# A change to a kernel

A Trainium2 kernel in Tile. Each change is traced through the code before it is run; then its result is given, and at the end why.

## The inputs

From the reference program:

~~~python
kernel_name = 'mk_adaln_attn_ffn_d1_seqx_r4_c9ca4f'
~~~

The reference program's inputs, by name, type and shape:

~~~text
x: float32 [4, 512, 512]
fside_BxSxS_0: float32 [4, 512, 512]
cond_512: float32 [4, 128]
L0_cond_w: float32 [512]
L0_cond_u: float32 [512]
L0_attn_ln1_g: float32 [512]
L0_attn_ln1_b: float32 [512]
L0_attn_ln2_g: float32 [512]
L0_attn_ln2_b: float32 [512]
L0_attn_tm_w: float32 [512]
L0_attn_tm_u: float32 [512]
L0_attn_tm_mu_r: float32 [512]
L0_attn_tm_mu_k: float32 [512]
L0_attn_tm_mu_v: float32 [512]
L0_attn_tm_Wr: float32 [512, 512]
L0_attn_tm_Wk: float32 [512, 512]
L0_attn_tm_Wv: float32 [512, 512]
L0_attn_tm_Wout: float32 [512, 512]
L0_attn_cm_mu_r: float32 [512]
L0_attn_cm_mu_k: float32 [512]
L0_attn_cm_Wr: float32 [512, 512]
L0_attn_cm_Wk: float32 [512, 512]
L0_attn_cm_Wv: float32 [512, 512]
L0_cond2_w: float32 [512]
L0_cond2_u: float32 [512]
L0_ffn_gate_w: float32 [32, 512]
L0_ffn_gate_bias: float32 [32]
L0_ffn_fc1_w: float32 [256, 512]
L0_ffn_fc2_w: float32 [512, 256]
L0_ffn_w1: float32 [32, 256, 256]
L0_ffn_w2: float32 [32, 256, 256]
L0_ffn_shared_up_w: float32 [1024, 512]
L0_ffn_shared_down_w: float32 [512, 1024]
~~~

## The kernel

This version passes the check below. Parts that the changes do not touch are left out, as marked.

~~~python
import math
from contextlib import ExitStack
import concourse.bass as bass
import concourse.tile as tile
from concourse import mybir
from concourse._compat import with_exitstack
from concourse.masks import make_identity, make_upper_triangular
F32 = mybir.dt.float32
AF = mybir.ActivationFunctionType
ALU = mybir.AluOpType
AX = mybir.AxisListType
P = 128
B = 4
T = 512
C = 512
NC = C // P
E = 32
G = 4
EG = E // G
NT = T // P
BIG = 3.0e38
K = 8
NI = B * NT
ROWS = B * T
REGION = ROWS + P
PAIRS = 80
MIXED = 16
WIDTH = 256 + E + 1
SUMS = 4
EXP30 = math.exp(30.0)
UNIT = NC * T
VECS = [
    "L0_cond_w", "L0_cond_u", "L0_cond2_w", "L0_cond2_u",
    "L0_attn_ln1_g", "L0_attn_ln1_b", "L0_attn_ln2_g", "L0_attn_ln2_b", "L0_attn_tm_u",
    "L0_attn_tm_mu_r", "L0_attn_tm_mu_k", "L0_attn_tm_mu_v", "L0_attn_cm_mu_r", "L0_attn_cm_mu_k",
]
@with_exitstack
def model_kernel(ctx: ExitStack, tc: tile.TileContext, a: dict, out: bass.AP):
    nc = tc.nc
    const = ctx.enter_context(tc.tile_pool(name="const", bufs=1))
    keep = ctx.enter_context(tc.tile_pool(name="keep", bufs=1))
    dram = ctx.enter_context(tc.tile_pool(name="dram", bufs=1, space=bass.MemoryType.DRAM))
    big = keep.tile([P, 16 * UNIT], F32, tag="big", name="big")
    def views(first, n, count):
        o = first * UNIT
        return [big[:, o + i * n : o + (i + 1) * n] for i in range(count)]
    class Ring:
        def __init__(self, all_views):
            self.all, self.i = all_views, -1
        def __call__(self):
            self.i += 1
            return self.all[self.i % len(self.all)]
    def chunked(v, n=NC):
        return v.rearrange("p (c t) -> p c t", c=n)
    done = [None]
    def product(dst, lhs, rhs, n):
        for k in range(n):
            done[0] = nc.tensor.matmul(dst, lhsT=lhs(k), rhs=rhs(k), start=(k == 0), stop=(k == n - 1))
    ab = ctx.enter_context(ExitStack())
    psum = ab.enter_context(tc.tile_pool(name="psum", bufs=4, space=bass.MemoryType.PSUM))
    cpool = ab.enter_context(tc.tile_pool(name="cpool", bufs=1))
    bp = ab.enter_context(tc.tile_pool(name="bpool", bufs=1))
    def acc_tile():
        return psum.tile([P, 2, T], F32, tag="ps", name="ps")
    used = 0
    def ring(n, count, chunks=None):
        nonlocal used
        vs = [big[:, used + i * n : used + (i + 1) * n] for i in range(count)]
        used += n * count
        return Ring([chunked(v, chunks) for v in vs] if chunks else vs)
    y_ring = ring(UNIT, 3, NC)
    w_ring = ring(UNIT, 3, NC)
    m_ring = ring(UNIT, 3, NC)
    d_ring = ring(UNIT, 2, NC)
    g_ring = ring(UNIT, 1, NC)
    r_ring = ring(2 * T, 2, 2)
    h_ring = ring(UNIT, 1, NC)
    z_ring = ring(UNIT, 1, NC)
    z_ring.all.append(cpool.tile([P, NC, T], F32, tag="z", name="z"))
    step_rings = {"fnum": ring(T, 2), "euv": ring(T, 1)}
    assert used <= 16 * UNIT
    lat_ring = Ring([cpool.tile([P, NT, WIDTH], F32, tag=f"lat{i}", name="lat") for i in range(2)])
    side = cpool.tile([P, 10 * T], F32, tag="side", name="side")
# ... lines 84 to 87 left out
    step_rings["k"].all += ring(T, 1).all
    assert used <= 16 * UNIT
    zero = z_ring.all[0].rearrange("p c t -> p (c t)")
    z_again = {0: y_ring.all[1], 1: y_ring.all[2], 2: y_ring.all[1]}
    sh_own = bp.tile([P, NC, T], F32, tag="sh", name="sh")
    shs = [[sh_own, chunked(views(13, UNIT, 1)[0])], [sh_own, chunked(side[:, :UNIT])]]
    halves_at = [views(9, 2 * T, 4), views(9, 2 * T, 1) + [side[:, UNIT + i * 2 * T : UNIT + (i + 1) * 2 * T] for i in range(3)]]
    bases = [[[chunked(v, 2) for v in vs[:2]], [chunked(v, 2) for v in vs[2:]]] for vs in halves_at]
    ET = mybir.EngineType
    written = ctx.enter_context(ExitStack())
    written.enter_context(tc.manual_schedule(engines={ET.PE, ET.SP, ET.DVE, ET.Activation}))
    first_k = step_rings["k"]()
    nc.sync.dma_start(first_k, a["side"][0, 0])
    vec = const.tile([P, len(VECS) * NC], F32, tag="vec", name="vec")
    nc.sync.dma_start(vec, a["vecs"])
    temb = const.tile([B, P], F32, tag="temb", name="temb")
    nc.sync.dma_start(temb, a["cond"])
    first_y = y_ring()
    for h in range(2):
        nc.sync.dma_start(
            first_y[:, 2 * h : 2 * h + 2, :], a["x"][0, 2 * h : 2 * h + 2].rearrange("c p t -> p c t")
        )
    ones = const.tile([P, P], F32, tag="ones", name="ones")
    nc.vector.memset(ones, 1.0)
    ident = const.tile([P, P], F32, tag="ident", name="ident")
    make_identity(nc, ident)
    def exps():
        nc.scalar.preload_act_table_set("natural_log_exp_and_others")
    exps()
    def col(name, c):
        i = VECS.index(name) * NC + c
        return vec[:, i : i + 1]
    def cols(name):
        i = VECS.index(name) * NC
        return vec[:, i : i + NC]
    ews = {}
    for cond in ("L0_cond", "L0_cond2"):
        ew = ews[cond] = const.tile([P, NC], F32, tag=cond + "ew", name="ew")
        nc.scalar.activation(ew, cols(cond + "_w"), AF.Exp)
        nc.scalar.activation(ew, ew, AF.Exp, scale=-1.0)
    tm_ub = const.tile([P, NC], F32, tag="tm_ub", name="tm_ub")
    nc.gpsimd.tensor_scalar(tm_ub, cols("L0_attn_tm_u"), math.log(1e8), None, ALU.add)
    own_g, prior_g, own_b = {}, {}, {}
    for which, mus in (("ln1", ("tm_mu_k", "tm_mu_v", "tm_mu_r")), ("ln2", ("cm_mu_k", "cm_mu_r"))):
        for mu in mus:
            own_g[mu] = const.tile([P, NC], F32, tag=mu + "g", name="own_g")
            prior_g[mu] = const.tile([P, NC], F32, tag=mu + "p", name="prior_g")
            own_b[mu] = const.tile([P, NC], F32, tag=mu + "b", name="own_b")
            m, g, b = (cols("L0_attn_" + n) for n in (mu, which + "_g", which + "_b"))
            nc.gpsimd.tensor_tensor(own_g[mu], m, g, ALU.mult)
            nc.gpsimd.tensor_tensor(own_b[mu], m, b, ALU.mult)
            nc.gpsimd.tensor_scalar(prior_g[mu], m, -1.0, 1.0, ALU.mult, ALU.add)
            nc.gpsimd.tensor_tensor(prior_g[mu], prior_g[mu], g, ALU.mult)
    def time_factor():
        tsum = const.tile([B, 1], F32, tag="tsum", name="tsum")
        nc.vector.tensor_reduce(tsum, temb, axis=AX.X, op=ALU.add)
        diagonal = const.tile([B, B], F32, tag="diagonal", name="diagonal")
        nc.vector.tensor_scalar(diagonal, ident[:B, :B], tsum, None, ALU.mult)
        ps = acc_tile()
        nc.tensor.matmul(ps[:, 0, :B], lhsT=ones[:B, :], rhs=diagonal, start=True, stop=True)
        tf = const.tile([P, B], F32, tag="tf", name="tf")
        nc.scalar.activation(tf, ps[:, 0, :B], AF.Sigmoid)
        tf_decay = const.tile([P, B], F32, tag="tf_decay", name="tf_decay")
        nc.vector.tensor_scalar(tf_decay, tf, 0.5, 0.5, ALU.mult, ALU.add)
        for cond, ew in ews.items():
            dec = decays[cond] = const.tile([P, B, NC], F32, tag=cond + "decay", name="decay")
# ... lines 154 to 156 left out
            rests[cond] = const.tile([P, B, NC], F32, tag=cond + "rest", name="rest")
            less = const.tile([P, B, NC], F32, tag=cond + "less", name="less")
# ... lines 159 to 162 left out
    tf_neg = const.tile([P, B], F32, tag="tf_neg", name="tf_neg")
    eps = const.tile([P, 1], F32, tag="eps", name="eps")
    nc.vector.memset(eps, 1e-5)
    mean_w = const.tile([P, P], F32, tag="mean_w", name="mean_w")
    nc.vector.memset(mean_w, 1.0 / C)
    tiny = const.tile([P, 1], F32, tag="tiny", name="tiny")
    nc.vector.memset(tiny, 1e-30)
    before = const.tile([P, P], F32, tag="before", name="before")
    make_upper_triangular(nc, before, 1.0, diag=False)
    upto = const.tile([E, E], F32, tag="upto", name="upto")
    make_upper_triangular(nc, upto, 1.0, diag=True)
    lower = const.tile([P, G, G], F32, tag="lower", name="lower")
    nc.vector.memset(lower, 0.0)
    for g in range(1, G):
        nc.vector.memset(lower[:, g, 0:g], 1.0)
    def numbers(tag, p, n, step, base=0, pool=const):
        t = pool.tile([p, n], F32, tag=tag, name=tag)
        nc.gpsimd.iota(t, [[step, n]], base=base, channel_multiplier=0, allow_small_or_imprecise_dtypes=True)
        return t
    region = numbers("region", P, E, REGION, 1)
    token = const.tile([P, NI], F32, tag="token", name="token")
    nc.gpsimd.iota(token, [[P, NI]], base=0, channel_multiplier=1, allow_small_or_imprecise_dtypes=True)
    seen = const.tile([P, E], F32, tag="seen", name="seen")
    nc.vector.memset(seen, 0.0)
    x_dram = dram.tile([E * REGION + 3 * P, WIDTH], F32, tag="x_dram", name="x_dram")
    sum_dram = [dram.tile([ROWS + P, 256], F32, tag=f"sum{i}", name=f"sum{i}") for i in range(SUMS)]
    z_dram = [dram.tile([NC, P, T], F32, tag=f"z{b}", name=f"z{b}") for b in range(B)]
    base_dram = [dram.tile([NC, P, T], F32, tag=f"base{b}", name=f"base{b}") for b in range(B)]
    ekx_dram = [dram.tile([NC, P, 2, T], F32, tag=f"ekx{b}", name=f"ekx{b}") for b in range(B)]
    def wkv(b, cond, dst, first):
        summed = first and b == 0
        def tmp(tag):
            return step_rings[tag]()
        def load(c):
            if first and b == c == 0:
                return first_k
            k = tmp("k")
            nc.sync.dma_start(k, a["side"][b, c])
            if first:
                return k
            ekx = tmp("ekx").rearrange("p (i t) -> p i t", i=2)
            nc.sync.dma_start(ekx, ekx_dram[b][c])
            return k, ekx
        def chunk(c):
            if first:
                return ahead.pop(0), tmp("ekx").rearrange("p (i t) -> p i t", i=2)
            return ahead.pop(0)
        def exp_k(k, ekx):
            if first:
                nc.scalar.activation(ekx[:, 1, :], k, AF.Exp)
        def exp_u(c, k):
            eu = tmp("eu")
            nc.scalar.activation(eu, k, AF.Exp, bias=col(cond + "_u", c))
            return eu
        def finish():
            c, den, num, inv = behind.pop()
            nc.vector.tensor_tensor(den, den, inv, ALU.mult)
            nc.vector.scalar_tensor_tensor(num, inv, 1e8, num, ALU.min, ALU.mult)
            nc.vector.scalar_tensor_tensor(dst[:, c, :], den, -2.0, num, ALU.add, ALU.mult)
        depth = 2 if first else 1
        ahead, behind = [load(c) for c in range(depth)], []
        yield
# ... lines 225 to 227 left out
        if summed:
            time_factor()
        nc.scalar.activation(dst, dst, AF.Sigmoid)
        exps()
        yield
        for c in range(NC):
            decb = decays[cond][:, b, c : c + 1].to_broadcast([P, T])
            if c + depth < NC:
                ahead.append(load(c + depth))
            ek, ekv = ekx[:, 0, :], ekx[:, 1, :]
            if first:
                nc.vector.tensor_scalar(ek, ekv, EXP30, None, ALU.min)
                nc.vector.scalar_tensor_tensor(ekv, ekv, EXP30, k, ALU.min, ALU.mult)
                nc.sync.dma_start(ekx_dram[b][c], ekx)
            den, num = tmp("fden"), tmp("fnum")
            for f, data in ((den, ek), (num, ekv)):
# ... lines 244 to 261 left out
            if summed:
                ps = acc_tile()[:, 0, :]
                nc.tensor.matmul(ps, lhsT=ident, rhs=euv, start=True, stop=False)
                nc.tensor.matmul(ps, lhsT=ident, rhs=num, start=False, stop=True)
            else:
                ps = num
                nc.vector.tensor_tensor(num, num, euv, ALU.add)
            nc.vector.scalar_tensor_tensor(num, ps, tf_neg[:, b : b + 1], dst[:, c, :], ALU.mult, ALU.mult)
            behind.append((c, den, num, inv))
            if c + 1 < NC:
                k, ekx = next_k, next_ekx
# ... lines 273 to 277 left out
    def first_wkv(b):
        y = ys[b] = y_ring() if b else first_y
        if b:
            nc.sync.dma_start(y, a["x"][b].rearrange("c p t -> p c t"))
        yield from wkv(b, "L0_cond", y, True)
    def second_wkv(b):
        z = zs[b] = z_ring()
        nc.gpsimd.dma_start(z, base_dram[b][:, :, :].rearrange("c p t -> p c t"))
        yield from wkv(b, "L0_cond2", z, False)
        if b + 1 < B:
            nc.gpsimd.dma_start(z_dram[b][:, :, :].rearrange("c p t -> p c t"), z)
        yield
    halves = [slice(0, NC // 2), slice(NC // 2, NC)]
    def over(v):
        return v.unsqueeze(1).to_broadcast([P, NC // 2, T])
    def layernorm(src, which, *mus, lone=False):
        sq = h_ring()
        def add_up(dst, v):
            nc.vector.tensor_tensor(dst, v[:, halves[0], :], v[:, halves[1], :], ALU.add)
            nc.vector.tensor_tensor(dst[:, 0, :], dst[:, 0, :], dst[:, 1, :], ALU.add)
        def mean(i, v, n):
            product(ps[:, i, :], lambda k: mean_w, lambda k: v[:, k, :], n)
        if not lone:
            add_up(sq[:, halves[0], :], src)
            yield
        ps = acc_tile()
        mean(0, *((src, NC) if lone else (sq, 1)))
        yield
        xc = d_ring()
        for s in halves:
            nc.vector.tensor_tensor(xc[:, s, :], src[:, s, :], over(ps[:, 0, :]), ALU.subtract)
            nc.scalar.activation(sq[:, s, :], xc[:, s, :], AF.Square)
        if not lone:
            yield
            add_up(sq[:, halves[0], :], sq)
        mean(1, sq, NC if lone else 1)
        yield
        rstd = cpool.tile([P, T], F32, tag="rstd", name="rstd")
# ... lines 316 to 320 left out
        nc.vector.scalar_tensor_tensor(rstd, step, 1.5, rstd, ALU.add, ALU.mult)
        for s in halves:
            nc.vector.tensor_tensor(xc[:, s, :], xc[:, s, :], over(rstd), ALU.mult)
        yield
        ms = []
        for mu in mus:
            m = m_ring()
            nc.scalar.copy(m[:, :, 0], own_b[mu])
            for c in range(NC):
                nc.scalar.activation(
# ... lines 331 to 335 left out
                )
            ms.append(m)
            yield
        return ms
# ... lines 340 to 344 left out
    def load_weights():
        name = next(coming, None)
        if name:
            here.append((name, w_ring()))
            nc.sync.dma_start(here[-1][1], a[name])
    def dense(name, m):
        while len(here) < 3:
# ... lines 352 to 357 left out
        got = []
        for s in halves:
            ps = acc_tile()
            for k in range(NC):
                for i in range(2):
# ... lines 363 to 366 left out
                    )
            got.append((s, ps))
            yield
        return got
# ... lines 371 to 374 left out
        for s, ps in (yield from dense("tm_Wk", mk)):
# ... lines 376 to 380 left out
        for s, ps in (yield from dense("tm_Wv", mv)):
            nc.vector.tensor_tensor(g[:, s, :], g[:, s, :], ps, ALU.mult)
        yield
        for s, ps in (yield from dense("tm_Wr", mr)):
# ... lines 385 to 389 left out
        for s, ps in (yield from dense("tm_Wout", g)):
# ... lines 391 to 394 left out
    def add_to_base(b, v):
        nc.gpsimd.dma_start(base_dram[b][:, :, :].rearrange("c p t -> p c t"), v, accum_op=ALU.add)
# ... lines 397 to 399 left out
        for s, ps in (yield from dense("cm_Wr", mr)):
# ... lines 401 to 404 left out
        for s, ps in (yield from dense("cm_Wk", mk)):
# ... lines 406 to 408 left out
        for s, ps in (yield from dense("cm_Wv", k2)):
# ... lines 410 to 413 left out
    fg = bp.tile([P, NC, 256 + E], F32, tag="fg", name="fg")
    gate_b = const.tile([P, E], F32, tag="gate_b", name="gate_b")
    def load_router():
        nc.sync.dma_start(fg[:, :, :256], a["fc1"])
        nc.sync.dma_start(fg[:, :, 256:], a["gate_w"])
        nc.sync.dma_start(gate_b, a["gate_b"].to_broadcast([P, E]))
    def small(tag, shape, dtype=F32, bufs=1):
        return bp.tile([P, *shape], dtype, tag=tag, name=tag, bufs=bufs)
    def route(b):
# ... lines 423 to 425 left out
        for t in range(0, NT, 2):
# ... lines 427 to 430 left out
            nc.scalar.activation(score[:, t : t + 2, :], ps[:, :, 256 : 256 + E], AF.Sigmoid)
            nc.scalar.copy(lats[:, t : t + 2, :256], ps[:, :, :256])
        sb = small("sb", [NT * G, EG])
        nc.vector.tensor_tensor(
# ... lines 435 to 443 left out
        )
        other = gs.unsqueeze(2).to_broadcast([P, NT, G, G])
        own = gs.unsqueeze(3).to_broadcast([P, NT, G, G])
        ahead = small("ahead", [NT, G, G])
        equal = small("equal", [NT, G, G])
        nc.vector.tensor_tensor(ahead, other, own, ALU.is_gt)
        nc.vector.tensor_tensor(equal, other, own, ALU.is_equal)
        nc.vector.tensor_tensor(
            equal, equal, lower.unsqueeze(1).to_broadcast([P, NT, G, G]), ALU.mult
# ... lines 453 to 458 left out
        on = small("on", [NT * G])
# ... lines 460 to 475 left out
        prior = small("prior", [NT, E])
        for t in range(NT):
            last = seen if t == 0 else prior[:, t - 1, :]
            nc.vector.tensor_copy(prior[:, t, :], seen) if t == 0 else nc.vector.tensor_tensor(
                prior[:, t, :], last, mask[:, t - 1, :], ALU.add
            )
# ... lines 482 to 491 left out
        ps = acc_tile()
        flat = ps[:, 0, : NT * E]
        nc.tensor.matmul(
            flat, lhsT=before, rhs=mask.rearrange("p t e -> p (t e)"), start=True, stop=False
        )
        nc.tensor.matmul(
            flat, lhsT=ones, rhs=prior.rearrange("p t e -> p (t e)"), start=False, stop=True
        )
        rows = small("rows", [NT, E])
        nc.vector.tensor_tensor(
            rows, flat.rearrange("p (t e) -> p t e", t=NT),
            region.unsqueeze(1).to_broadcast([P, NT, E]), ALU.add,
        )
        nc.vector.tensor_tensor(rows, rows, mask, ALU.mult)
        eight = small("eight", [NT, K])
        for t in range(NT):
            nc.vector.max(out=eight[:, t, :], in_=rows[:, t, :])
        index = small("index", [NT * K], mybir.dt.uint32, bufs=2)
        nc.vector.tensor_scalar(index, eight.rearrange("p t k -> p (t k)"), -1.0, None, ALU.add)
        yield
        for t in range(NT):
            i = b * NT + t
            s = nc.gpsimd.tensor_copy(lats[:, t, 256 + E : 257 + E], token[:, i : i + 1])
            tc.add_manual_dep(
                s.ins, done[0].ins.name,
                mybir.DependencyInfo(mybir.DependencyClass.Sync, mybir.DependencyReason.DATA),
                reason="a tile's scatters at a time",
            )
            for k in range(K):
                i = t * K + k
                s = nc.gpsimd.indirect_dma_start(
                    out=x_dram[:, :],
                    out_offset=bass.IndirectOffsetOnAxis(ap=index[:, i : i + 1], axis=0),
                    in_=lats[:, t, :],
                    in_offset=None,
                    bounds_check=E * REGION - 1,
                )
                tc.declare_no_dep(s.ins, group="scatter", reason="no two write one row")
                tc.add_to_no_dep_group("scatter", s.ins)
            yield
    pieces = iter([(n, q, i) for g in range(2) for q in range(2) for n in ("up", "down") for i in range(2)])
    sw_here = []
    def shared_ahead():
        while len(sw_here) < 3:
            piece = next(pieces, None)
            if piece is None:
                break
            n, q, i = piece
            w = bp.tile([P, NC, 2 * P], F32, tag="sw", name="sw", bufs=3)
            nc.sync.dma_start(w, a[n][q][:, :, i * 2 * P : (i + 1) * 2 * P])
            sw_here.append(w)
    def shared_weights():
        shared_ahead()
        return sw_here.pop(0)
    def shared(g):
        rows = (2 * g, 2 * g + 1)
        z = []
        for b in rows:
            if b + 1 < B:
                z.append(z_again[b])
                nc.sync.dma_start(z[-1], z_dram[b][:, :, :].rearrange("c p t -> p c t"))
            else:
                z.append(zs[b])
        shared_ahead()
        yield
        sh, base = shs[g], bases[g]
        stores = []
        def store():
            for i, j in stores:
                engine = nc.scalar if g and j else nc.sync
                engine.dma_start(base_dram[rows[i]][halves[j]].rearrange("c p t -> p c t"), base[i][j])
            stores.clear()
        for q in range(2):
            for s in halves:
                w = shared_weights()
                for i in range(2):
# ... lines 568 to 572 left out
                yield
            for j, s in enumerate(halves):
                w = shared_weights()
                if q == 0:
                    for i in range(2):
                        nc.sync.dma_start(base[i][j], base_dram[rows[i]][s].rearrange("c p t -> p c t"))
                for i in range(2):
                    ps = acc_tile()
                    for f in range(2):
                        product(ps[:, f, :], lambda k: w[:, k, f * P : (f + 1) * P], lambda k: sh[i][:, k, :], NC)
                    nc.vector.tensor_tensor(base[i][j], base[i][j], ps, ALU.add)
                store()
                if q == 1:
                    stores += [(0, j), (1, j)]
                yield
        store()
    def load_experts(unit):
        v = big[:, unit * UNIT : (unit + 1) * UNIT].rearrange("p (e w n) -> p e w n", e=2, w=2)
        for i, n in enumerate(("w1", "w2")):
            nc.sync.dma_start(v[:, :, i, :], a[n][2 * unit : 2 * unit + 2].rearrange("e p k c -> p e (k c)"))
    def clear_tails():
        zeros = bp.tile([P, WIDTH], F32, tag="zeros", name="zeros")
        nc.vector.memset(zeros, 0.0)
        nc.gpsimd.iota(
            zeros[:, 256 + E : 257 + E], [[0, 1]], base=ROWS, channel_multiplier=1,
            allow_small_or_imprecise_dtypes=True,
        )
        for i in range(3):
            if i < 2:
                spare = x_dram[E * REGION : E * REGION + 2 * P, :].rearrange("(p j) n -> j p n", j=2)[i]
            else:
                spare = x_dram[E * REGION + 2 * P :, :]
            s = nc.gpsimd.dma_start(spare, zeros)
            tc.declare_no_dep(s.ins, group="scatter", reason="no two write one row")
            tc.add_to_no_dep_group("scatter", s.ins)
        yield
        ps = acc_tile()
        nc.tensor.matmul(ps[:1, 0, :E], lhsT=ones[:, 0:1], rhs=seen, start=True, stop=True)
        tail = bp.tile([1, E], F32, tag="tail", name="tail")
        nc.vector.tensor_tensor(tail, ps[:1, 0, :E], region[:1, :], ALU.add)
        ends = bp.tile([1, E], mybir.dt.int32, tag="ends", name="ends")
        nc.vector.tensor_scalar(ends, tail, -1.0, None, ALU.add)
        yield
        for e in range(E):
            _, (row,) = nc.values_load_multi_w_load_instructions(
                ends[0:1, e : e + 1], engines=[mybir.EngineType.SP], min_val=0, max_val=E * REGION,
                skip_runtime_bounds_check_because="a region has room for every row and a slot's tail",
            )
            s = nc.sync.dma_start(x_dram[bass.ds(row, P), :], zeros)
            tc.declare_no_dep(s.ins, group="scatter", reason="no two write one row but with zeros")
            tc.add_to_no_dep_group("scatter", s.ins)
            if e % 4 == 3:
                yield
    def slot_table():
        single_no = numbers("single_no", E, 2 * MIXED, 1, pool=bp)
        pair_no = numbers("pair_no", E, PAIRS, 1, pool=bp)
        pair_row = numbers("pair_row", 1, PAIRS, 2 * P, pool=bp)
        full = numbers("full", E, ROWS // P, P, pool=bp)
        evens = numbers("evens", E, MIXED, 2, pool=bp)
        ps = acc_tile()
        nc.tensor.matmul(ps[:E, 0, 0:1], lhsT=seen, rhs=ones[:, 0:1], start=True, stop=True)
        count = bp.tile([E, 1], F32, tag="count", name="count")
        nc.vector.tensor_copy(count, ps[:E, 0, 0:1])
        filled = bp.tile([E, ROWS // P], F32, tag="filled", name="filled")
        nc.vector.tensor_scalar(filled, full, count, None, ALU.is_lt)
        kinds = bp.tile([E, 2], F32, tag="kinds", name="kinds")
        halves_of = filled.rearrange("e (n i) -> e i n", i=2)
        tiles = bp.tile([E, 2], F32, tag="tiles", name="tiles")
# ... lines 641 to 643 left out
        room = bp.tile([E, 1], F32, tag="room", name="room")
        nc.vector.tensor_scalar(room, kinds[:, 1:2], -2.0 * P, float(REGION), ALU.mult, ALU.add)
        behind = bp.tile([E, 1], F32, tag="behind", name="behind")
        nc.vector.tensor_scalar(behind, kinds[:, 1:2], 2.0 * P, None, ALU.mult)
        yield
        ps = acc_tile()
        nc.tensor.matmul(ps[:E, 0, 0:2], lhsT=upto, rhs=kinds, start=True, stop=True)
        nc.tensor.matmul(ps[:E, 1, 0:1], lhsT=ones[:E, :E], rhs=kinds[:, 0:1], start=True, stop=True)
        end = bp.tile([E, 3], F32, tag="end", name="end")
        nc.vector.tensor_copy(end[:, 0:2], ps[:E, 0, 0:2])
        nc.vector.tensor_copy(end[:, 2:3], ps[:E, 1, 0:1])
        mixed = bp.tile([E, MIXED], F32, tag="mixed", name="mixed")
        nc.vector.tensor_scalar(mixed, evens, end[:, 2:3], None, ALU.is_lt)
        first = bp.tile([E, 1], F32, tag="first", name="first")
        nc.vector.tensor_reduce(first, mixed, axis=AX.X, op=ALU.add)
        nc.vector.tensor_tensor(end[:, 1:2], end[:, 1:2], first, ALU.add)
        past = bp.tile([E, PAIRS], F32, tag="past", name="past")
        nc.vector.tensor_scalar(past, pair_no, end[:, 1:2], None, ALU.is_ge)
        past_1 = bp.tile([E, 2 * MIXED], F32, tag="past_1", name="past_1")
        nc.vector.tensor_scalar(past_1, single_no, end[:, 0:1], None, ALU.is_ge)
        begin = bp.tile([E, 1], F32, tag="begin", name="begin")
        nc.vector.tensor_tensor(begin, end[:, 0:1], kinds[:, 0:1], ALU.subtract)
        own_1 = bp.tile([E, 2 * MIXED], F32, tag="own_1", name="own_1")
        nc.vector.scalar_tensor_tensor(own_1, single_no, begin, past_1, ALU.is_ge, ALU.subtract)
        yield
        ps = acc_tile()
        nc.tensor.matmul(ps[:1, 0, :PAIRS], lhsT=ones[:E, 0:1], rhs=past, start=True, stop=True)
        nc.tensor.matmul(ps[:1, 0, P : P + PAIRS], lhsT=room, rhs=past, start=True, stop=True)
        nc.tensor.matmul(ps[:1, 1, : 2 * MIXED], lhsT=ones[:E, 0:1], rhs=past_1, start=True, stop=True)
        nc.tensor.matmul(ps[:1, 1, P : P + 2 * MIXED], lhsT=behind, rhs=own_1, start=True, stop=True)
        expert = bp.tile([1, PAIRS], F32, tag="expert", name="expert")
        nc.vector.tensor_scalar(expert, ps[:1, 0, :PAIRS], float(E - 1), None, ALU.min)
        row = bp.tile([1, PAIRS], F32, tag="row", name="row")
        nc.vector.tensor_scalar(first[:1, :], first[:1, :], -2.0 * P, None, ALU.mult)
        nc.vector.scalar_tensor_tensor(row, pair_row, first[:1, :], ps[:1, 0, P : P + PAIRS], ALU.add, ALU.add)
        nc.vector.tensor_scalar(row, row, float(E * REGION), None, ALU.min)
        expert_1 = bp.tile([1, MIXED, 2], F32, tag="expert_1", name="expert_1")
        row_1 = bp.tile([1, MIXED, 2], F32, tag="row_1", name="row_1")
        flat = lambda v: v.rearrange("o n i -> o (n i)")
        nc.vector.tensor_copy(flat(expert_1), ps[:1, 1, : 2 * MIXED])
        nc.vector.scalar_tensor_tensor(
            flat(row_1), flat(expert_1), float(REGION), ps[:1, 1, P : P + 2 * MIXED], ALU.mult, ALU.add
        )
        spare_1 = bp.tile([1, MIXED, 2], F32, tag="spare_1", name="spare_1")
# ... lines 688 to 690 left out
        for i in range(2):
            for got, of_pair, off in ((expert_1, expert, 0.0), (row_1, row, float(i * P))):
                g, pair = got[:, :, i], of_pair[:, :MIXED]
                nc.vector.scalar_tensor_tensor(g, g, -off, pair, ALU.add, ALU.subtract)
                nc.vector.tensor_tensor(g, g, mixed[:1, :], ALU.mult)
                nc.vector.scalar_tensor_tensor(g, g, off, pair, ALU.add, ALU.add)
        for (w, c, x), e, r in ((where, expert, row), (where_1, flat(expert_1), flat(row_1))):
            nc.vector.tensor_scalar(w, e, float(UNIT // 2), None, ALU.mult)
            nc.vector.tensor_scalar(c, e, 256.0, None, ALU.add)
            nc.vector.tensor_copy(x, r)
    def tables(n, tag):
        return [const.tile([1, n], mybir.dt.int32, tag=tag + i, name=tag + i) for i in "wcx"]
    where, where_1 = tables(PAIRS, "where_"), tables(2 * MIXED, "single_")
    W1 = {b: first_wkv(b) for b in range(B)}
    W2 = {b: second_wkv(b) for b in range(B)}
    TM = {b: time_mix(b) for b in range(B)}
    CM = {b: channel_mix(b) for b in range(B)}
    R = {b: route(b) for b in range(B)}
    S = {g: shared(g) for g in range(2)}
    def run(*steps):
        for g in steps:
            next(g, None)
    def clear_sum(i, j):
        s = sum_dram[i]
        if j < 2:
            nc.sync.dma_start(s[j * ROWS // 2 : (j + 1) * ROWS // 2, :].rearrange("(p r) n -> p (r n)", p=P), zero)
        else:
            nc.sync.dma_start(s[ROWS:, :], zero[:, :256])
    sums = iter([(i, j) for j in range(3) for i in range(SUMS)])
    def begin_base(b):
        nc.sync.dma_start(base_dram[b][:, :, :], a["x"][b])
    w1, w2, t, c, r, sh = W1, W2, TM, CM, R, S
    nc.gpsimd.memset(zero, 0.0)
    run(*[w1[0]] * 7, w1[1], w1[0], w1[0], w1[0], w1[1], w1[0])
    for _ in range(3):
        load_weights()
    begin_base(0)
    run(t[0], w1[1], t[0], w1[1], t[0], t[0], t[0], t[0], t[0], t[0])
    run(w1[1], w1[1], t[0], t[0], t[0])
    run(w1[1], w1[1], t[0], t[0], t[0])
    run(w1[1], w1[2], w1[1], w1[1])
    begin_base(1)
    run(t[1], t[0], t[0], t[1], t[0], w1[2], w1[2], w1[2], t[1], t[1], t[0], t[1], t[1], t[0])
    c3 = c[B - 1]
    def together(t, c, then, *fill):
        left = list(fill)
        def f(n):
            for _ in range(n):
                run(*left.pop(0))
                part = next(sums, None)
                if part:
                    clear_sum(*part)
# ... lines 743 to 759 left out
        if then is not c3:
# ... lines 761 to 766 left out
            run(then, then, then, then, c, c)
        else:
            f(2)
            run(c, t, then, then, c, then, t)
# ... lines 771 to 799 left out
        def piece(g, *steps):
            run(sh[g], *steps)
            load_experts(next(units))
# ... lines 803 to 826 left out
    with (
        tc.tile_pool(name="epool", bufs=2, reuse_waits="tile") as ep,
    ):
        slot_psum = ExitStack()
        eps_ = slot_psum.enter_context(
            tc.tile_pool(name="epsum", bufs=2, space=bass.MemoryType.PSUM, reuse_waits="tile")
        )
        def table(t, at, n, engine, most):
            _, got = nc.values_load_multi_w_load_instructions(
                t[0:1, at : at + n], engines=[engine], min_val=0, max_val=most,
                skip_runtime_bounds_check_because="the table is clamped when it is made",
            )
            return got
        def of_pair(which, i, engine, most):
            if i < MIXED:
                return table(where_1[which], 2 * i, 2, engine, most)
            return table(where[which], i, 1, engine, most) * 2
        def fetch(i):
            xg = ep.tile([P, 2, WIDTH], F32, tag="xg", name="xg", bufs=6)
            rows = of_pair(2, i, ET.SP, E * REGION)
            if i < MIXED:
                for j, row in enumerate(rows):
                    nc.sync.dma_start(xg[:, j, :], x_dram[bass.ds(row, P), :])
            else:
                nc.sync.dma_start(xg, x_dram[bass.ds(rows[0], 2 * P), :].rearrange("(p j) n -> p j n", j=2))
            return xg
        def tile4(tag, shape, bufs=2):
            return ep.tile([P, *shape], F32, tag=tag, name=tag, bufs=bufs)
        def turn(src, tag):
            ps = eps_.tile([P, 2, 2, P], F32, tag=tag, name=tag)
            for j in range(2):
                for k in range(2):
                    nc.tensor.transpose(ps[:, k, j, :], src[:, j, k * P : (k + 1) * P], ident)
            return ps
        def weights(at, of, k):
            return big[:, bass.ds(at + (of * 2 + k) * 256, 256)]
        def rows_times(src, at, of, tag):
            ps = eps_.tile([P, 2, 256], F32, tag=tag, name=tag)
            for j in range(2):
                for k in range(2):
                    nc.tensor.matmul(
                        ps[:, j, :], lhsT=src[:, k, j, :], rhs=weights(at[j], of, k),
                        start=(k == 0), stop=(k == 1),
                    )
            return ps
        def inner(src, w):
            ps = eps_.tile([P, 2, 2, P], F32, tag="h_ps", name="h_ps")
            for m in range(2):
                for k in range(2):
                    nc.tensor.matmul(
                        ps[:, m, :, :], lhsT=w[:, k, m * P : (m + 1) * P], rhs=src[:, k, :, :],
                        start=(k == 0), stop=(k == 1),
                    )
            return ps
        def slots(i, xg):
            ps = turn(xg, "xt_ps")
            xt = tile4("xt", [2, 2, P])
            if i < MIXED:
                nc.vector.tensor_copy(xt, ps)
            else:
                nc.scalar.copy(xt, ps)
                w1 = tile4("w1", [2, 256])
                o = of_pair(0, i, ET.Activation, (E - 1) * (UNIT // 2))[0]
                nc.scalar.copy(w1.rearrange("p k n -> p (k n)"), big[:, bass.ds(o, 512)])
            yield
            at = of_pair(0, i, ET.PE, (E - 1) * (UNIT // 2))
            h = tile4("ht", [2, 2, P])
            if i < MIXED:
                ps = rows_times(xt, at, 0, "h_ps")
                r = tile4("hr", [2, 256])
                nc.scalar.activation(r, ps, AF.Relu)
                yield
                ps = turn(r, "ht_ps")
                nc.scalar.activation(h, ps, AF.Square)
            else:
                ps = inner(xt, w1)
                r = tile4("hr", [2, 256])
                nc.scalar.activation(r, ps.rearrange("p m j r -> p m (j r)"), AF.Relu)
                yield
                nc.vector.tensor_tensor(h.rearrange("p m j r -> p m (j r)"), r, r, ALU.mult)
            yield
            ps = rows_times(h, at, 1, "y_ps")
            y = tile4("yo", [2, 256], bufs=6)
            index = ep.tile([P, 2], mybir.dt.uint32, tag="index", name="index", bufs=9)
            nc.vector.tensor_copy(index, xg[:, :, 256 + E])
            for j, column in enumerate(of_pair(1, i, ET.DVE, 256 + E - 1)):
                nc.vector.tensor_scalar(y[:, j, :], ps[:, j, :], xg[:, j, bass.ds(column, 1)], None, ALU.mult)
                nc.gpsimd.indirect_dma_start(
                    out=sum_dram[(2 * i + j) % SUMS][:, :],
                    out_offset=bass.IndirectOffsetOnAxis(ap=index[:, j : j + 1], axis=0),
                    in_=y[:, j, :], in_offset=None,
                    bounds_check=ROWS + P - 1, compute_op=ALU.add,
                )
            yield
        live = []
        with tc.manual_schedule(engines={ET.DVE}):
            for i in range(PAIRS + 3):
                if i < PAIRS:
                    live.append(slots(i, fetch(i)))
                for s in live:
                    next(s, None)
                if len(live) > 3:
                    live.pop(0)
        slot_psum.close()
        fc2 = tile4("fc2", [2, C], bufs=1)
        nc.sync.dma_start(fc2, a["fc2"])
        base = []
        for b in range(B):
            base.append(tile4(f"base{b}", [NC, T], bufs=1) if b + 1 < B else chunked(views(13, UNIT, 1)[0]))
            if b + 1 < B:
                nc.sync.dma_start(base[b], base_dram[b][:, :, :].rearrange("c p t -> p c t"))
        got = Ring([v.rearrange("p (t n) -> p t n", t=NT) for v in views(1, NT * 256, 4 * SUMS)])
        lat_t = Ring([chunked(v, 2) for v in views(10, 2 * T, 2)])
        res_ring = Ring([chunked(v, 2) for v in views(11, 2 * T, 4)])
        with tc.tile_pool(name="fpsum", bufs=2, space=bass.MemoryType.PSUM, reuse_waits="tile") as fps:
            for b in range(B):
                parts = []
                for s in sum_dram:
                    g = got()
                    nc.sync.dma_start(g, s[b * T : (b + 1) * T, :].rearrange("(t p) n -> p t n", p=P))
                    parts.append(g)
                if b + 1 == B:
                    nc.sync.dma_start(base[b], base_dram[b][:, :, :].rearrange("c p t -> p c t"))
                while len(parts) > 1:
                    for i in range(len(parts) // 2):
                        nc.vector.tensor_tensor(parts[i], parts[i], parts.pop(), ALU.add)
                ps = fps.tile([P, 2, T], F32, tag="lt", name="lt")
                for t in range(NT):
                    for k in range(2):
                        nc.tensor.transpose(
                            ps[:, k, t * P : (t + 1) * P], parts[0][:, t, k * P : (k + 1) * P], ident
                        )
                yl = lat_t()
                nc.scalar.copy(yl, ps)
                for j in range(2):
                    ps = fps.tile([P, 2, T], F32, tag="ps", name="ps")
                    for i in range(2):
                        o = (2 * j + i) * P
                        product(ps[:, i, :], lambda k: fc2[:, k, o : o + P], lambda k: yl[:, k, :], 2)
                    res = res_ring()
                    nc.vector.tensor_tensor(res, base[b][:, 2 * j : 2 * j + 2, :], ps, ALU.add)
                    nc.sync.dma_start(out[b, 2 * j : 2 * j + 2].rearrange("c p t -> p c t"), res)
def kernel(**inputs):
    import numpy as np
    import concourse.bacc as bacc
    from concourse.bass_utils import run_bass_kernel_spmd
    inp = {k: np.asarray(v) for k, v in inputs.items()}
    def chunks(m):
        return m.reshape(-1, P, m.shape[-1]).transpose(1, 0, 2)
    arrays = {
        "x": inp["x"].transpose(0, 2, 1).reshape(B, NC, P, T),
        "side": inp["fside_BxSxS_0"].transpose(0, 2, 1).reshape(B, NC, P, T),
        "cond": inp["cond_512"],
        "vecs": np.concatenate([inp[n].reshape(NC, P).T for n in VECS], axis=1),
        "gate_w": chunks(inp["L0_ffn_gate_w"].T),
        "gate_b": inp["L0_ffn_gate_bias"].reshape(1, E),
        "up": np.stack([chunks(m.T) for m in np.split(inp["L0_ffn_shared_up_w"], 2, axis=0)]),
        "down": np.stack([chunks(m.T) for m in np.split(inp["L0_ffn_shared_down_w"], 2, axis=1)]),
        "fc1": chunks(inp["L0_ffn_fc1_w"].T),
        "fc2": chunks(inp["L0_ffn_fc2_w"].T),
        "w1": inp["L0_ffn_w1"].transpose(0, 2, 1).reshape(E, 2, P, 256).transpose(0, 2, 1, 3),
        "w2": inp["L0_ffn_w2"].transpose(0, 2, 1).reshape(E, 2, P, 256).transpose(0, 2, 1, 3),
    }
    for n in ("tm_Wr", "tm_Wk", "tm_Wv", "tm_Wout", "cm_Wr", "cm_Wk", "cm_Wv"):
        arrays[n] = chunks(inp["L0_attn_" + n].T)
    nc = bacc.Bacc("TRN2", target_bir_lowering=False, num_devices=1)
    feed, args = {}, {}
    for n, v in arrays.items():
        feed[f"in_{n}"] = np.ascontiguousarray(v)
        args[n] = nc.dram_tensor(f"in_{n}", v.shape, mybir.dt.from_np(v.dtype), kind="ExternalInput").ap()
    out = nc.dram_tensor("out_0", (B, NC, P, T), F32, kind="ExternalOutput").ap()
    with tile.TileContext(nc) as tc:
        model_kernel(tc, args, out)
    r = run_bass_kernel_spmd(nc, [feed], core_ids=[0])
    got = r.results[0]["out_0"]
    return np.ascontiguousarray(got.reshape(B, C, T).transpose(0, 2, 1))
~~~

## The check

Each version is built for the chip and then run in the instruction-level simulator with its race detector on. The run must end, and the outputs must be finite and agree with the reference within bounds. A version can fail by a data race, a semaphore race, a deadlock, NaN or inf, wrong values, a read of memory that it has not written, or a refusal by the build. The simulator fills memory that was never written with NaN and refuses most reads of bytes that still belong to an earlier tile. Tile gives a tile its slot at its first write; tiles of one tag take their slots in the order in which the code first writes them, while other ready work may be reordered; a deadlock over slots is found when the kernel is built. The race detector takes semaphore waits and drains, with what follows from them, as order. Queue order serves between TensorE's matmuls and transposes, except in the row-tile case below; on another engine it does not order a compute instruction's write after an earlier compute instruction's read, whatever the distance. It also counts as data races, when nothing orders them, two engines on one PSUM bank and 32-partition quadrant, reads included; two matmuls from different row tiles of one tiling mode into one bank and quadrant; and two Pool instructions in which different Q7 cores both read or both write the same 16 partitions, the cores being counted from each operand's start partition. A wait on an engine's compute instruction covers its earlier compute instructions. Most reads of SBUF or PSUM bytes last written under another tensor's name are refused, padding included.

## Change 1, to the kernel above

~~~diff
--- before.py
+++ after.py
@@ -26,7 +26,7 @@
 PAIRS = 80
 MIXED = 16
 WIDTH = 256 + E + 1
-SUMS = 4
+SUMS = 3
 EXP30 = math.exp(30.0)
 UNIT = NC * T
 VECS = [
@@ -911,12 +911,15 @@
             nc.vector.tensor_copy(index, xg[:, :, 256 + E])
             for j, column in enumerate(of_pair(1, i, ET.DVE, 256 + E - 1)):
                 nc.vector.tensor_scalar(y[:, j, :], ps[:, j, :], xg[:, j, bass.ds(column, 1)], None, ALU.mult)
-                nc.gpsimd.indirect_dma_start(
-                    out=sum_dram[(2 * i + j) % SUMS][:, :],
+                s = nc.gpsimd.indirect_dma_start(
+                    out=sum_dram[(2 * i + j if i < MIXED else i) % SUMS][:, :],
                     out_offset=bass.IndirectOffsetOnAxis(ap=index[:, j : j + 1], axis=0),
                     in_=y[:, j, :], in_offset=None,
                     bounds_check=ROWS + P - 1, compute_op=ALU.add,
                 )
+                if i >= MIXED:
+                    tc.declare_no_dep(s.ins, group=f"pair{i}", reason="rows of one expert")
+                    tc.add_to_no_dep_group(f"pair{i}", s.ins)
             yield
         live = []
         with tc.manual_schedule(engines={ET.DVE}):
@@ -932,9 +935,13 @@
         nc.sync.dma_start(fc2, a["fc2"])
         base = []
         for b in range(B):
-            base.append(tile4(f"base{b}", [NC, T], bufs=1) if b + 1 < B else chunked(views(13, UNIT, 1)[0]))
-            if b + 1 < B:
-                nc.sync.dma_start(base[b], base_dram[b][:, :, :].rearrange("c p t -> p c t"))
+            base.append([
+                tile4(f"base{b}{j}", [2, T], bufs=1) if (b, j) < (B - 1, 1) else chunked(views(13, 2 * T, 1)[0], 2)
+                for j in range(2)
+            ])
+            for j, s in enumerate(halves):
+                if (b, j) < (B - 1, 1):
+                    nc.sync.dma_start(base[b][j], base_dram[b][s].rearrange("c p t -> p c t"))
         got = Ring([v.rearrange("p (t n) -> p t n", t=NT) for v in views(1, NT * 256, 4 * SUMS)])
         lat_t = Ring([chunked(v, 2) for v in views(10, 2 * T, 2)])
         res_ring = Ring([chunked(v, 2) for v in views(11, 2 * T, 4)])
@@ -943,10 +950,10 @@
                 parts = []
                 for s in sum_dram:
                     g = got()
-                    nc.sync.dma_start(g, s[b * T : (b + 1) * T, :].rearrange("(t p) n -> p t n", p=P))
+                    nc.sync.dma_start(g, s[b * T : (b + 1) * T, :].rearrange("(p t) n -> p t n", t=NT))
                     parts.append(g)
                 if b + 1 == B:
-                    nc.sync.dma_start(base[b], base_dram[b][:, :, :].rearrange("c p t -> p c t"))
+                    nc.sync.dma_start(base[b][1], base_dram[b][halves[1]].rearrange("c p t -> p c t"))
                 while len(parts) > 1:
                     for i in range(len(parts) // 2):
                         nc.vector.tensor_tensor(parts[i], parts[i], parts.pop(), ALU.add)
@@ -957,14 +964,16 @@
                             ps[:, k, t * P : (t + 1) * P], parts[0][:, t, k * P : (k + 1) * P], ident
                         )
                 yl = lat_t()
-                nc.scalar.copy(yl, ps)
+                nc.scalar.copy(
+                    yl.rearrange("q k (p t) -> q k t p", t=NT), ps.rearrange("q k (t p) -> q k t p", t=NT)
+                )
                 for j in range(2):
                     ps = fps.tile([P, 2, T], F32, tag="ps", name="ps")
                     for i in range(2):
                         o = (2 * j + i) * P
                         product(ps[:, i, :], lambda k: fc2[:, k, o : o + P], lambda k: yl[:, k, :], 2)
                     res = res_ring()
-                    nc.vector.tensor_tensor(res, base[b][:, 2 * j : 2 * j + 2, :], ps, ALU.add)
+                    nc.vector.tensor_tensor(res, base[b][j], ps, ALU.add)
                     nc.sync.dma_start(out[b, 2 * j : 2 * j + 2].rearrange("c p t -> p c t"), res)
 def kernel(**inputs):
     import numpy as np
~~~

### Trace

1. The hunks, in order.
 - `SUMS = 3`: `sum_dram` has three tensors, `sums` yields 9 pieces instead of 12, and `got` has 12 views.
 - The scatter: for `i >= MIXED` both columns `j` of slot `i` accumulate into `sum_dram[i % 3]`, and the two DMAs form a no-dependence group `pair{i}`. For `i < MIXED` the index is `(2 * i + j) % 3`.
 - `base` becomes halves: seven epool tiles `[2, T]`, and the last half in `views(13, 2 * T, 1)`.
 - The sum load is laid out as `(p t)` instead of `(t p)`.
 - The last half of base 3 is loaded late.
 - `yl` is written through a permuted pattern.
 - `base[b][j]` feeds the last add.

2. Clearing with three sums. A piece with `j < 2` covers 1024 rows of 256, which is 2048 elements per partition and the width of `zero`. The third kind covers 128 rows. `sums = iter(...)` runs j outermost, so 9 pieces cover all rows 0..2175 of three tensors. They are taken in `f` of `together`, partly left out. The printed `next(sums, None)` tolerates a shorter list, and 9 pieces need no more trips than 12 did. Nothing is left uncleared on the printed lines.

3. The reduction of three parts. With length 3 the inner range is 1, and parts[0] += popped parts[2]. With length 2, parts[0] += parts[1]. Each sum is counted once. The load count is 4 * 3 = 12, equal to the views of `got`. Each view is 1024 elements, so they cover units 1 to 6 inclusive, apart from units 10, 11, 12 and 13.

4. The token order. `(p t)` puts token 4p + t in partition p, slot t. The transpose writes it to `ps[:, k, t*128 + p]`. The copy's input is viewed as k, t, p and its output `(p t)` is permuted to the same order, so the value lands at column 4p + t. For p = 0, t = 1: ps column 128 goes to yl column 1, token 1. For p = 127, t = 3: ps column 511 goes to yl column 511. All 512 columns are written before `product` reads them. Operands are fp32 and have three free dims, ScalarE reads PSUM and writes SBUF; that is legal.

5. The base halves. `(b, j) < (3, 1)` holds for 7 of 8 cases, and each is filled from `base_dram[b][s]`, shape [2,128,512] turned to [128,2,512]. The eighth is filled in trip b = 3 before its add. Its bytes are the first half of unit 13 of `big`, last read as expert weights. They are the same tile, so Tile tracks that order. `res` uses units 11 and 12. No overlap.

6. Space, in bytes per partition with 32-byte padding. `big` is 131072. The printed const tiles: vec 224, temb 512, ones, ident, mean_w and before 2048, two ew 64, tm_ub 32, fifteen gains 480, four time tiles 128, six decay/rest/less 384, tf_neg, eps and tiny 96, upto 128, lower 64, region 128, token 64, seen 128, gate_b 128, tables 960 + 384. The sum is 5952. The epool: xg 2312 padded to 2336, times 6 = 14016; xt, w1, ht and hr 16384; yo 12288; index 288; fc2 4096; base 7 * 4096 = 28672; together 75744. The total is 212768 against about 212,800, with next to nothing left. Const tiles in left-out lines could disturb this, but the printed sum fits.

7. The mixed slots. For i = 0 the tensors are 0 and 1; for i = 1 they are 2 and 0; for i = 15 they are 0 and 1. These keep Tile's dependences, so a repeat of a tensor waits. Slot 16 uses tensor 1 for both columns. Its group is only `pair16`, so its order against slot 15 stays tracked.

8. Within a real pair, can the two unordered accumulates name one row? The reason given is "rows of one expert". The pair fetch is `x_dram[bass.ds(rows[0], 2 * P), :].rearrange("(p j) n -> p j n", j=2)`, so column j holds rows 2p + j. A token is routed to one expert once, so token indices differ. The tail is one store of `zeros` over 128 consecutive rows, row r + q with index ROWS + q. With the pair count apparently taken from filled tiles two at a time (the lines making `kinds` are left out), the second tile has at least one real row, so at most 127 tail rows fall in the pair, all with different indices. Real pairs are disjoint.

9. What does an unused slot fetch? For i past the last pair, every expert counts as past. The row is 256i - 256*first + sum(REGION - 256*pairs_e), which is at least E * REGION, and `nc.vector.tensor_scalar(row, row, float(E * REGION), None, ALU.min)` clamps it there. The fetch reads the spare rows E*REGION to E*REGION + 255.

10. Who wrote those? In `clear_tails`, for i = 0 and 1, `spare = ...rearrange("(p j) n -> j p n", j=2)[i]` receives the same `zeros`. Spare row 2p and spare row 2p + 1 both carry index ROWS + p. The fetch puts row 2p in `xg[p, 0]` and 2p + 1 in `xg[p, 1]`. So `index[p, 0] == index[p, 1] == 2048 + p` for all 128 partitions. Both columns accumulate into rows 2048..2175, and since the change into the same tensor: for i = 79, 79 % 3 = 1 for both.

11. Do unused slots occur? There are 16384 routed rows. Thirty-two experts need at most 160 tiles, which is what 80 pairs are sized for. With ordinary counts about half a tile per expert is wasted, near 144 tiles, so around 72 slots are used and the last several are spare. Only near-worst rounding fills all 80.

12. Is anything else ordering the two? Both are issued from the Pool queue. The Trainium skill's DMA page says that DMAs through one engine or queue are not ordered and that an accumulate beside another access of the same bytes must wait on the earlier semaphore; otherwise an addition can be lost. The wait was what Tile's dependence on `sum_dram` gave, and the group removes it. The second DMA waits for DVE's write of `y[:, 1, :]`, which does not wait for the first DMA: `y[:, 0, :]` is a different part and only read by it. No printed line closes the order.

13. Are wrong values possible? The colliding rows are past ROWS, the addends are zero, and the final load reads rows below 2048 only. The result stays right. The fault is only the access conflict. The existing `scatter` group leaves many dynamic scatters into `x_dram` unordered and passes with distinct rows, which fits a detector that compares the addresses really touched; here these coincide.

14. Weighing. Layout, reduction, space and base halves close, though space has next to nothing to spare. The remaining fault is the pair of unordered read-modify-write DMAs on rows 2048..2175 of one sum tensor in each spare slot, met near the end of the slot loop. The forecast is a data race; the doubt is how the detector treats declared groups on indirect accumulates.

Verdict before the run: it fails with a data race (chance of passing: 32 in 100).

### Result

The version failed with a data race.

~~~text
RaceCondition: Single-core race (core 0)
READ(sum2_169) without proper synchronization with prior op WRITE(sum2_169) that updates DMASW6_49 to 592, but this READ only waited on DMASW6_49 >= 576. Both are SDMA packets (numbered per (queue, engine) ring, over the whole run, in the order their producers registered them): prior is packet #294 on SWDGE queue 0 (qPoolDynamic) engine 0; current is packet #295 on SWDGE queue 0 (qPoolDynamic) engine 0: same ring (engine 0), but no packet from #294 up to (not including) #295 carries DMB, and a bit on the later packet itself orders nothing before it. Remedy: DMB on the earlier packet (or one be [cut]
Prior Instruction I-7047 :  PL DMACopy wait:S[DVE_49]>=1160 out=[dt.float32@sum2_169_set:[[256, 2176], [1, 256]]] in=[dt.float32@yo_7038_set:[[512, 128], [1, 256]], dt.uint32@index_7039_set:[[2, 128], [1, 1]], R[Pool_val_2175_7045]] queue=qPoolDynamic mode=Copy oob_is_err=True cce_op=AluOpType.add single_packet=False ant_dge_precooked=False  update:S[DMASW6_49]+=16
Current Instruction I-7051 :  PL DMACopy wait:S[DVE_49]>=1161 out=[dt.float32@sum2_169_set:[[256, 2176], [1, 256]]] in=[dt.float32@yo_7038_set+256:[[512, 128], [1, 256]], dt.uint32@index_7039_set+1:[[2, 128], [1, 1]], R[Pool_val_2175_7049]] queue=qPoolDynamic mode=Copy oob_is_err=True cce_op=AluOpType.add single_packet=False ant_dge_precooked=False  update:S[DMASW7_49]+=16
~~~

## Trying a fix

Steps 10 and 12 found it: `I-7047` and `I-7051` are columns 0 and 1 (offset 256 of `yo`) of one spare slot, both adding into `sum2_169` at rows 2048 to 2175. `DMASW6_49` reaching 592 is unwaited inside `pair{i}`; the spare rows need distinct indices.

~~~diff
--- before.py
+++ after.py
@@ -594,10 +594,10 @@
         zeros = bp.tile([P, WIDTH], F32, tag="zeros", name="zeros")
         nc.vector.memset(zeros, 0.0)
-        nc.gpsimd.iota(
-            zeros[:, 256 + E : 257 + E], [[0, 1]], base=ROWS, channel_multiplier=1,
-            allow_small_or_imprecise_dtypes=True,
-        )
-        for i in range(3):
+        for i in (1, 0, 2):
             if i < 2:
+                nc.gpsimd.iota(
+                    zeros[:, 256 + E : 257 + E], [[0, 1]], base=ROWS * (1 - i), channel_multiplier=1,
+                    allow_small_or_imprecise_dtypes=True,
+                )
                 spare = x_dram[E * REGION : E * REGION + 2 * P, :].rearrange("(p j) n -> j p n", j=2)[i]
             else:
~~~

Odd spare rows now carry indices 0 to 127, even ones still 2048 to 2175, so a spare slot's columns touch different rows. The odd addends are zero, and other slots stay ordered. The second `iota` must wait for the first store's read of `zeros`; `scatter` should exempt only group members. No space is added. Remaining doubts are that wait and a race hidden later in the run. Chance of passing: 85 in 100.

The patched version passed the check.

The pass confirms that distinct spare indices end the conflict and that the second `iota` causes no deadlock; nothing was run on a chip. The patch cures the fault for the check and keeps the whole change. The second `iota` now waits for the first store's read of `zeros`. Odd spare rows now add zeros to sum rows 0 to 127, which the output reads.

## Why change 1 failed

The Trainium skill's DMA page gives the deciding rule: an accumulate reads its destination and writes it later, so another accumulate on the same bytes must first wait for its semaphore; sharing a queue is no substitute. Before the change `(2 * i + j) % SUMS` with four sums gave the columns different tensors, and no group removed waits between accumulates.

A chip could lose one of the colliding additions, but every addend there is zero and the final load reads only rows below 2048.

On a chip. Only the checker objects to this; by the code and the pages no harm to the result on a chip follows (not run).

The trace in hindsight. The trace's forecast was right. Steps 9, 10 and 12 decided it, and they hold.

Step 11's "around 72 slots are used" is a guess about the routing. Steps 2, 6 and 8 lean partly on left-out lines.

The failure settles step 14's doubt: a declared group does not excuse accumulates whose addresses coincide. The patched version passed with only the spare rows' indices and the order of their stores altered. That supports step 8, as real pairs did not collide in that run, and step 11, as spare slots occurred.

To carry over. When a change declares two accumulating scatters independent, check the indices of padding and unused slots as well as the real rows. Filler rows copied from one source can carry the same destination index into both.
